# A change to a kernel

A Trainium2 kernel in raw Bass. Each change is traced through the code before it is run; then its result is given, and at the end why.

## The inputs

From the reference program:

~~~python
kernel_name = 'mk_decoder_preln_d4_seqx_r8_7ec63b'
~~~

The reference program's inputs, by name, type and shape:

~~~text
x: float32 [1, 1024, 128]
ctx_1024: float32 [1, 6404, 128]
mask_BxS2_bf1: bool [1, 6404]
mask_Bx1x1xS2_ik0: int32 [1, 1, 1, 6404]
L0_attn_W_Q: float32 [128, 128]
L0_attn_W_K: float32 [128, 128]
L0_attn_W_V: float32 [128, 128]
L0_attn_W_O: float32 [128, 128]
L0_xattn_Wq: float32 [128, 1024]
L0_xattn_bq: float32 [1024]
L0_xattn_Wk: float32 [128, 1024]
L0_xattn_bk: float32 [1024]
L0_xattn_Wv: float32 [128, 1024]
L0_xattn_bv: float32 [1024]
L0_xattn_Wo: float32 [1024, 128]
L0_xattn_bo: float32 [128]
L0_ffn_w1_w: float32 [512, 128]
L0_ffn_w1_s: float32 [512]
L0_ffn_w2_w: float32 [512, 128]
L0_ffn_w2_s: float32 [512]
L0_ffn_h1_w: float32 [512, 512]
L0_ffn_h1_s: float32 [512]
L0_ffn_h2_w: float32 [512, 512]
L0_ffn_h2_s: float32 [512]
L0_ffn_w3_w: float32 [128, 512]
L0_ffn_w3_s: float32 [128]
L1_attn_Wq: float32 [128, 1024]
L1_attn_bq: float32 [1024]
L1_attn_Wk: float32 [128, 1024]
L1_attn_bk: float32 [1024]
L1_attn_Wv: float32 [128, 1024]
L1_attn_bv: float32 [1024]
L1_attn_Wo: float32 [1024, 128]
L1_attn_bo: float32 [128]
L1_xattn_Wq: float32 [128, 128]
L1_xattn_Wkv: float32 [128, 256]
L1_ffn_W1: float32 [512, 128]
L1_ffn_b1: float32 [512]
L1_ffn_W2: float32 [128, 512]
L1_ffn_b2: float32 [128]
L2_attn_W_in: float32 [192, 128]
L2_attn_W_gate: float32 [192, 128]
L2_attn_conv_w: float32 [192, 1, 4]
L2_attn_conv_b: float32 [192]
L2_attn_W_out: float32 [128, 192]
L2_attn_rg_in_w: float32 [192, 192]
L2_attn_rg_in_b: float32 [192]
L2_attn_rg_gate_w: float32 [192, 192]
L2_attn_rg_gate_b: float32 [192]
L2_attn_forget_lambda: float32 [192]
L2_attn_mlp_gate_w: float32 [192, 128]
L2_attn_mlp_up_w: float32 [192, 128]
L2_attn_mlp_down_w: float32 [128, 192]
L2_attn_norm1_w: float32 [128]
L2_attn_norm2_w: float32 [128]
L2_xattn_Wq: float32 [128, 128]
L2_xattn_Wk: float32 [128, 128]
L2_xattn_Wv: float32 [128, 128]
L2_xattn_Wo: float32 [128, 128]
L2_ffn_sim_matrix: float32 [128, 16]
L2_ffn_gates: float32 [16]
L2_ffn_q_proj: float32 [16, 128, 128]
L2_ffn_k_proj: float32 [16, 128, 128]
L2_ffn_v_proj: float32 [16, 128, 128]
L2_ffn_o_proj: float32 [16, 128, 128]
L3_attn_W_Q: float32 [8, 16, 16]
L3_attn_W_K: float32 [8, 16, 16]
L3_attn_W_V: float32 [8, 16, 16]
L3_attn_W_G: float32 [128, 128]
L3_attn_W_O: float32 [128, 128]
L3_attn_gn_weight: float32 [128]
L3_attn_gn_bias: float32 [128]
L3_xattn_Wq: float32 [128, 128]
L3_xattn_bq: float32 [128]
L3_xattn_Wk: float32 [128, 128]
L3_xattn_bk: float32 [128]
L3_xattn_Wv: float32 [128, 128]
L3_xattn_bv: float32 [128]
L3_xattn_Wo: float32 [128, 128]
L3_xattn_bo: float32 [128]
L3_ffn_gate: float32 [128, 8]
L3_ffn_experts_w1: float32 [8, 128, 512]
L3_ffn_experts_w2: float32 [8, 512, 128]
L3_ffn_experts_w3: float32 [8, 128, 512]
~~~

## The kernel

This version passes the check below. Parts that the changes do not touch are left out, as marked.

~~~python
from contextlib import ExitStack
import math
import numpy as np
import concourse.bass as bass
from concourse import mybir
F32 = mybir.dt.float32
BF16 = mybir.dt.bfloat16
I32 = mybir.dt.int32
U32 = mybir.dt.uint32
ALU = mybir.AluOpType
ACT = mybir.ActivationFunctionType
AX = mybir.AxisListType.X
D = 128
S = 1024
HALF = 512
TOK_TILES = S // 128
CHUNK = 512
TPC = CHUNK // 128
# ... lines 19 to 25 left out
    def up(self):
        self.n += 1
        return self.sem, 1
# ... lines 29 to 31 left out
    def at(self, k):
        assert k > 0
        return self.sem, self.base + k
# ... lines 35 to 41 left out
        self.nc, self.ctx, self.semaphores, self.idle, self.tiles = nc, ctx, {}, [], 0
        self.ps = ctx.enter_context(nc.psum_tensor("ps", [128, 8, HALF], F32))
# ... lines 44 to 66 left out
def layer_norm(k, src, dst, tmp, center=True, weight=None, after=None):
    nc, ps, C = k.nc, k.ps, k.consts
# ... lines 69 to 88 left out
    def act():
        for h, sl in enumerate(HALVES):
            if center:
                nc.scalar.wait_ge(*centered.at(h + 1))
            elif after:
# ... lines 94 to 120 left out
    nc, ps = k.nc, k.ps
# ... lines 122 to 136 left out
        for half, sl in enumerate(HALVES):
# ... lines 138 to 148 left out
        for half, sl in enumerate(HALVES):
# ... lines 150 to 154 left out
        for half, sl in enumerate(HALVES):
# ... lines 156 to 160 left out
        for half, sl in enumerate(HALVES):
# ... lines 162 to 166 left out
        for half, sl in enumerate(HALVES):
# ... lines 168 to 170 left out
        for half, sl in enumerate(HALVES):
# ... lines 172 to 174 left out
        for half, sl in enumerate(HALVES):
# ... lines 176 to 179 left out
        for half, sl in enumerate(HALVES):
# ... lines 181 to 184 left out
        for half, sl in enumerate(HALVES):
# ... lines 186 to 191 left out
    nc, ps = k.nc, k.ps
# ... lines 193 to 217 left out
    nc, ps = k.nc, k.ps
# ... lines 219 to 235 left out
        for half, sl in enumerate(HALVES):
# ... lines 237 to 239 left out
        for half, sl in enumerate(HALVES):
# ... lines 241 to 245 left out
        for half, sl in enumerate(HALVES):
# ... lines 247 to 250 left out
        for half, sl in enumerate(HALVES):
# ... lines 252 to 256 left out
def recurrent_block(k, io, X, stack):
    nc, ps = k.nc, k.ps
# ... lines 259 to 295 left out
        for half, sl in enumerate(HALVES):
# ... lines 297 to 299 left out
        for half, sl in enumerate(HALVES):
# ... lines 301 to 303 left out
        for half, sl in enumerate(HALVES):
# ... lines 305 to 310 left out
        for half, sl in enumerate(HALVES):
# ... lines 312 to 315 left out
    def gates_act():
        for half, sl in enumerate(HALVES):
            for m in range(T):
                nc.scalar.wait_ge(*in_mm.at(2 * half + m + 1))
                nc.scalar.copy(u_pad[:, m, K - 1 + sl.start:K - 1 + sl.stop], ps[0:R, 4 + 2 * half + m, :]).then_inc(*u_in.up())
        for half, sl in enumerate(HALVES):
# ... lines 322 to 324 left out
        for half, sl in enumerate(HALVES):
# ... lines 326 to 328 left out
        for half, sl in enumerate(HALVES):
# ... lines 330 to 366 left out
        for half, sl in enumerate(HALVES):
# ... lines 368 to 371 left out
        for half, sl in enumerate(HALVES):
# ... lines 373 to 379 left out
        for half, sl in enumerate(HALVES):
# ... lines 381 to 383 left out
        for half, sl in enumerate(HALVES):
            for m in range(T):
                nc.tensor.matmul(ps[0:R, 2 * half + m, :], lhsT=m_up[:, m * R:(m + 1) * R], rhs=h[:, sl], start=True, stop=True).then_inc(*up_mm.up())
        for half, sl in enumerate(HALVES):
# ... lines 388 to 392 left out
        for half, sl in enumerate(HALVES):
# ... lines 394 to 397 left out
        for half, sl in enumerate(HALVES):
# ... lines 399 to 402 left out
        for half, sl in enumerate(HALVES):
            nc.vector.wait_ge(*down_mm.at(half + 1))
            nc.vector.tensor_tensor(x[:, sl], x[:, sl], ps[:, 4 + 2 * half, :], ALU.add).then_inc(*x_down.up())
        for half, sl in enumerate(HALVES):
# ... lines 407 to 411 left out
def transpose_back(k, src, dst, parts, after, bank):
    nc, ps = k.nc, k.ps
# ... lines 414 to 420 left out
    def act():
        for h, sl in enumerate(HALVES):
            nc.scalar.wait_ge(*turned.at(h + 1))
            nc.scalar.copy(dst[:, sl], ps[0:parts, bank + h, :]).then_inc(*restored.up())
# ... lines 425 to 442 left out
def ffn_experts(k, io, X, stack):
    nc, ps = k.nc, k.ps
# ... lines 445 to 447 left out
     down_mm, weighed, x_added, turned, restored) = k("weights", "expert_in0", "expert_in1", "numbered", "zeroed", "logits_mm", "logits_set", "topped", "step",
# ... lines 449 to 456 left out
    top, both = k.tile(stack, "top", [128, TOK_TILES, 8]), k.tile(stack, "both", [128, TOK_TILES, 2])
# ... lines 458 to 549 left out
    def experts_act():
        for e in range(E):
            for half, sl in enumerate(HALVES):
# ... lines 553 to 558 left out
                if e == 0:
                    nc.scalar.wait_ge(*turned.at(half + 1))
                    nc.scalar.copy(wT[:, sl], ps[0:E, 3, :]).then_inc(*restored.up())
# ... lines 562 to 579 left out
        for half, sl in enumerate(HALVES):
# ... lines 581 to 586 left out
def values_by_token(k, h, w, heads, dv, V, after):
    nc, ps = k.nc, k.ps
    value_mm, values = k("value_mm", "values")
    width = min(HALF, heads * dv)
    per, n = width // dv, heads * dv // width
    def pe():
        for mark in after:
            nc.tensor.wait_ge(*mark)
        for j in range(TOK_TILES):
            for c in range(n):
# ... lines 597 to 599 left out
                nc.tensor.matmul(ps[:, 4 + i % 4, 0:width], lhsT=h[:, j * 128:(j + 1) * 128], rhs=w[:, c * width:(c + 1) * width],
                                 start=True, stop=True).then_inc(*value_mm.up())
    def act():
        for j in range(TOK_TILES):
            for c in range(n):
                i = j * n + c
                nc.scalar.wait_ge(*value_mm.at(i + 1))
                nc.scalar.copy(V[:, j, c * per:(c + 1) * per, 0:dv], ps[:, 4 + i % 4, 0:width].rearrange("p (h d) -> p h d", d=dv)).then_inc(*values.up())
# ... lines 608 to 610 left out
def cosformer(k, io, X, stack):
    nc, ps = k.nc, k.ps
    P, d, PER = 8, 64, 12
    (arrived, table_in, made, table_mm, table_scaled, table_set, qk_mm, q_set, k_set, value_mm, value_set, scored, weighted, weighed, summed, acc_copied,
     sums_mm, sums_step, spread_mm, scaled, out_mm, x_added) = k(
        "weights", "table_in", "made", "table_mm", "table_scaled", "table_set", "qk_mm", "q_set", "k_set", "value_mm", "value_set", "scored", "weighted", "weighed",
# ... lines 617 to 632 left out
    N = P * PER
    def unit(n):
# ... lines 635 to 637 left out
    def constants():
# ... lines 639 to 652 left out
        for half, sl in enumerate(HALVES):
# ... lines 654 to 656 left out
        nc.scalar.copy(table[:], ps[:, 6:8, :].rearrange("p a n -> p (a n)")).then_inc(*table_scaled.up())
# ... lines 658 to 661 left out
    def pe():
# ... lines 663 to 671 left out
        def keys(p):
            b = 4
            if p:
                take(4, k_set.at(p + 1))
            else:
                b = 6
                nc.tensor.wait_ge(*table_scaled.at(1))
            for half, sl in enumerate(HALVES):
                mm = nc.tensor.matmul(ps[:, b + half, :], lhsT=wk[:, p * 128:(p + 1) * 128], rhs=h[:, sl], start=True, stop=True)
            mm.then_inc(*qk_mm.up())
        def values(i, b):
            c, j = i // 4, 2 * (i % 4)
            take(b, value_set.at(i + 1))
            for x in range(2):
                mm = nc.tensor.matmul(ps[:, b + x, :], lhsT=h[:, (j + x) * 128:(j + x + 1) * 128], rhs=wv[:, c * HALF:(c + 1) * HALF], start=True, stop=True)
            mm.then_inc(*value_mm.up())
        def scores(n):
            p, c, kt, q, width = unit(n)
# ... lines 690 to 697 left out
        def products(n):
            p, c, kt, q, width = unit(n)
# ... lines 700 to 704 left out
            if n == 0 or n == PER * P // 2:
                nc.tensor.wait_ge(*value_set.at(4 if n == 0 else 8))
# ... lines 707 to 734 left out
        keys(0)
        for i in range(4):
            values(i, 2 * (i % 2))
        for n in range(N):
# ... lines 739 to 744 left out
            if p + 1 < P and u == 5:
                keys(p + 1)
# ... lines 747 to 760 left out
    def act():
        def copy_out(p, c):
# ... lines 763 to 765 left out
            nc.scalar.copy(Ur[:, p % 2, c, :], ps[:, 6 + c, :]).then_inc(*acc_copied.up())
# ... lines 767 to 782 left out
    def pool():
        for n in range(N):
            p, c, kt, q, width = unit(n)
# ... lines 786 to 794 left out
    def dve():
        def values(i, b):
            c, j = i // 4, 2 * (i % 4)
            nc.vector.wait_ge(*value_mm.at(i + 1))
            sl = slice(c * HALF, (c + 1) * HALF)
            nc.vector.tensor_tensor(V[:, j:j + 2, sl], ps[:, b:b + 2, :], bv[:, sl].unsqueeze(1).to_broadcast([128, 2, HALF]), ALU.add).then_inc(*value_set.up())
# ... lines 801 to 825 left out
        for n in range(N):
            p, c, kt, q, width = unit(n)
# ... lines 828 to 854 left out
def retention(k, io, X, stack):
    nc, ps = k.nc, k.ps
    H, d = 8, 16
    (arrived, made, sets_ready, qk_mm, rotating, q_set, k_set, value_mm, value_set, swish_mm, swished, scored, taken_dve, taken_act, weighed, zeroed,
     out_copied, means_mm, centered, squares, squares_mm, rooted, inverted, normal, out_mm, x_added) = k(
        "weights", "made", "sets_ready", "qk_mm", "rotating", "q_set", "k_set", "value_mm", "value_set", "swish_mm", "swished", "scored", "taken_dve", "taken_act",
# ... lines 861 to 892 left out
    def project_pe():
        nc.tensor.wait_ge(*arrived.all())
        nc.tensor.wait_ge(*made.at(3))
        for half, sl in enumerate(HALVES):
# ... lines 897 to 900 left out
        for j in range(TOK_TILES):
            mm = nc.tensor.matmul(ps[:, 4 + j // 4, (j % 4) * 128:(j % 4 + 1) * 128], lhsT=h[:, j * 128:(j + 1) * 128], rhs=w["W_V"][:], start=True, stop=True)
            if j % 4 == 3:
                mm.then_inc(*value_mm.up())
        for half, sl in enumerate(HALVES):
# ... lines 906 to 908 left out
        for half, sl in enumerate(HALVES):
# ... lines 910 to 922 left out
    def project_act():
        nc.scalar.wait_ge(*made.at(3))
        for part in range(2):
            nc.scalar.wait_ge(*value_mm.at(part + 1))
            src = ps[:, 4 + part, :].rearrange("p (j a g r) -> p j a g r", a=4, g=2, r=d)
            for g in range(2):
                nc.scalar.copy(V[:, 4 * part:4 * part + 4, :, g, 16 * g:16 * g + 16], src[:, :, :, g, :]).then_inc(*value_set.up())
        for half, sl in enumerate(HALVES):
# ... lines 931 to 943 left out
    def pe():
        def scores(n):
# ... lines 946 to 949 left out
            elif n == 2:
                nc.tensor.wait_ge(*value_set.at(4))
# ... lines 952 to 990 left out
        for half, sl in enumerate(HALVES):
            nc.tensor.wait_ge(*normal.at(3 * half + 3))
            nc.tensor.matmul(ps[:, 2 * half, :], lhsT=w["W_O"][:], rhs=O[:, sl], start=True, stop=True).then_inc(*out_mm.up())
    def act():
        def copy_out(half):
            nc.scalar.wait_ge(*weighed.at((second if half == 0 else len(units)) // 2))
            nc.scalar.copy(O[:, HALVES[half]], ps[:, 6 + half, :]).then_inc(*out_copied.up())
# ... lines 998 to 1003 left out
        for n in range(len(units)):
            if not diagonal(n):
# ... lines 1006 to 1008 left out
                nc.scalar.copy(Pr[:, n % 8, :, 0:width(n)], ps[:, 2 * (n % 3):2 * (n % 3) + 2, 0:width(n)]).then_inc(*taken_act.up())
# ... lines 1010 to 1046 left out
        for half, sl in enumerate(HALVES):
# ... lines 1048 to 1053 left out
def softmax_heads(k, Q, K, values, dv, O, heads, causal, heads_in, stack):
    nc, ps = k.nc, k.ps
    scored, shaded, maxed, exp_done, inverse, turned, act_turned, dve_turned, multiplied, out_done, head_in = k(
        "scored", "shaded", "maxed", "exp_done", "inverse", "turned", "act_turned", "dve_turned", "multiplied", "out_done", "head_in")
    N, room = heads * TOK_TILES, Q.shape[1]
# ... lines 1059 to 1117 left out
    def act():
        for n in range(N + 2):
# ... lines 1120 to 1126 left out
            if n >= 2:
                copies(nc.scalar, nc.scalar.copy, True, n - 2, act_turned)
# ... lines 1129 to 1161 left out
        self.mine, self.at, self.but = (k.tile(stack, n, [128, 4]) for n in ("mine", "at", "but"))
# ... lines 1163 to 1189 left out
def causal_attention(k, io, X, stack):
    nc, ps = k.nc, k.ps
# ... lines 1192 to 1194 left out
    maxima_mm, reduced, negated, turned, rows_set, scored, exp_done, selected, weighed, out_copied, zeroed = k(
        "maxima_mm", "reduced", "negated", "turned", "rows_set", "scored", "exp_done", "selected", "weighed", "out_copied", "zeroed")
# ... lines 1197 to 1234 left out
    for b in range(8):
        ms = m_of[b + 1] if b < 7 else []
        n = len(s_of[b])
        for x in range(0, n, 2):
            if x < n - 2:
                plan += [("maxima", m) for m in ms[len(ms) * x // (n - 2):len(ms) * (x + 2) // (n - 2)]]
            elif b < 7:
# ... lines 1242 to 1252 left out
        for half, sl in enumerate(HALVES):
# ... lines 1254 to 1259 left out
        for half, sl in enumerate(HALVES):
# ... lines 1261 to 1273 left out
    def project_act():
        nc.scalar.wait_ge(*sets.ready.at(1))
        for half, sl in enumerate(HALVES):
            nc.scalar.wait_ge(*rotating.at(6 * half + 6))
            nc.scalar.copy(K16[:, sl], raw["k"][:, sl]).then_inc(*k16_set.up())
            for g in range(4):
                nc.scalar.wait_ge(*q_set.at(4 * half + g + 1))
                nc.scalar.copy(Q16[:, g, sl], Qz[:, g, sl]).then_inc(*q16_set.up())
# ... lines 1282 to 1287 left out
    def pe():
# ... lines 1289 to 1348 left out
        for u, (kind, n) in enumerate(plan):
            if kind == "maxima":
                maxima(n, u % 3)
            elif kind == "turn":
# ... lines 1353 to 1373 left out
        for half in range(2):
            nc.tensor.wait_ge(*scaled.at(half + 1))
            nc.tensor.matmul(ps[:, 4 + half, :], lhsT=w["W_O"][:], rhs=On[:, half, :], start=True, stop=True).then_inc(*out_mm.up())
    def act():
        def copy_out(b):
            nc.scalar.wait_ge(*weighed.at(last_unit[b] // 2 + 1))
            nc.scalar.copy(Oc[:, blocks[b][0], blocks[b][1], :], ps[:, 6 + b % 2, :]).then_inc(*out_copied.up())
# ... lines 1381 to 1396 left out
    def dve():
        for u, (kind, n) in enumerate(plan):
# ... lines 1399 to 1414 left out
            elif kind == "turn":
# ... lines 1416 to 1423 left out
        for half, sl in enumerate(HALVES):
# ... lines 1425 to 1431 left out
        for half, sl in enumerate(HALVES):
# ... lines 1433 to 1439 left out
def attention_of_experts(k, io, X, stack):
    nc, ps = k.nc, k.ps
# ... lines 1442 to 1567 left out
        for half in range(2):
# ... lines 1569 to 1578 left out
    def project_act():
# ... lines 1580 to 1583 left out
        for half in range(2):
            nc.scalar.wait_ge(*values_turned.at(half + 1))
            nc.scalar.copy(V[:, 4 * half:4 * half + 4, :], ps[:, 6 + half, :].rearrange("p (j d) -> p j d", d=D)).then_inc(*values.up())
# ... lines 1587 to 1615 left out
        for half, sl in enumerate(HALVES):
# ... lines 1617 to 1621 left out
def cross_1(k, io, X, stack):
    nc, ps, ctx = k.nc, k.ps, k.context
    scale = 1.0 / math.sqrt(D)
    (arrived, zeroed, turned_mm, turned, query_mm, query_out, absorbed_mm, query_set, query16_set, keys16_set, value_mm, value_set, maxima_mm, reduced, least,
     parts_step, rows_mm, rows_set, scored, exp_done, summed, weighed, sums_mm, sums_inverted, scaled, x_added) = k(
        "weights", "zeroed", "turned_mm", "turned", "query_mm", "query_out", "absorbed_mm", "query_set", "query16_set", "keys16_set", "value_mm", "value_set",
# ... lines 1628 to 1664 left out
        for half, sl in enumerate(HALVES):
# ... lines 1666 to 1668 left out
        for half, sl in enumerate(HALVES):
            nc.tensor.wait_ge(*query_out.at(half + 1))
            nc.tensor.matmul(ps[:, half, :], lhsT=wkT[:], rhs=q[:, sl], start=True, stop=True).then_inc(*absorbed_mm.up())
    def query_act():
        nc.scalar.wait_ge(*turned_mm.at(1))
        nc.scalar.copy(wkT[:], ps[:, 6, 0:128]).then_inc(*turned.up())
        for half, sl in enumerate(HALVES):
            nc.scalar.wait_ge(*query_mm.at(half + 1))
            nc.scalar.copy(q[:, sl], ps[:, 4 + half, :]).then_inc(*query_out.up())
        for half, sl in enumerate(HALVES):
            nc.scalar.wait_ge(*query_set.at(half + 1))
            nc.scalar.copy(Q16[:, sl], Q[:, sl]).then_inc(*query16_set.up())
    def query_dve():
        for half, sl in enumerate(HALVES):
# ... lines 1683 to 1687 left out
    def pe():
# ... lines 1689 to 1701 left out
        def values(f):
            if f >= 4:
                nc.tensor.wait_ge(*value_set.at(f - 3))
            for x, t in enumerate(groups[f]):
                mm = nc.tensor.matmul(ps[:, f % 4, x * 128:(x + 1) * 128], lhsT=ctx.t[:, t * 128:(t + 1) * 128], rhs=wv[:], start=True, stop=True)
            mm.then_inc(*value_mm.up())
# ... lines 1708 to 1753 left out
        taken[0] = taken[2] = value_set.at(len(groups))
# ... lines 1755 to 1772 left out
    def act():
        for f, g in enumerate(groups):
            nc.scalar.wait_ge(*value_mm.at(f + 1))
            nc.scalar.copy(V[:, g[0]:g[-1] + 1, :].rearrange("p t e -> p (t e)"), ps[:, f % 4, 0:len(g) * 128]).then_inc(*value_set.up())
        for n in range(2 * U):
            half, u = n // U, n % U
            if n == 0:
                nc.scalar.wait_ge(*rows_mm.at(1))
                nc.scalar.copy(Qa[:, 0, :], ps[:, 4, :]).then_inc(*rows_set.up())
# ... lines 1782 to 1788 left out
            if n == U - 2:
                nc.scalar.wait_ge(*rows_mm.at(2))
                nc.scalar.copy(Qa[:, 1, :], ps[:, 4, :]).then_inc(*rows_set.up())
# ... lines 1792 to 1820 left out
        for half in range(2):
# ... lines 1822 to 1824 left out
        for half, sl in enumerate(HALVES):
# ... lines 1826 to 1837 left out
class Context:
# ... lines 1839 to 1845 left out
        self.t = k.tile(stack, "ctx", [128, self.padded])
# ... lines 1847 to 1849 left out
    def tiles_in(self, c):
        return min(TPC, self.tiles - TPC * c)
    def keys_in(self, c):
        return min(CHUNK, self.n_keys - CHUNK * c)
class MaskedContext:
    def __init__(self, k, io, ctx):
        nc = k.nc
        self.k, self.ctx, self.stack, self.early = k, ctx, ExitStack(), ExitStack()
        mask, n, tiles = io["mask_BxS2_bf1"], ctx.n_keys, ctx.tiles
        full, rest = n // 128, n % 128
        self.spread_in, self.tiles_in, self.padded, self.kept, self.dropped, self.added, self.mean_set, self.replaced, self.step, self.counted, self.bias_set = k.keep(
# ... lines 1861 to 1870 left out
        nc.scalar.dma_start(raw[0:full, :], mask[0:full * 128].rearrange("(c n) -> c n", n=128)).then_inc(*self.tiles_in.dma())
        if rest:
            nc.scalar.dma_start(raw[full:full + 1, 0:rest], mask[full * 128:n].unsqueeze(0)).then_inc(*self.tiles_in.dma())
# ... lines 1874 to 1876 left out
    def count(self):
        k, nc, raw, by_tile, tiles = self.k, self.k.nc, self.raw, self.by_tile, self.n_tiles
        nc.vector.wait_ge(*self.tiles_in.all())
# ... lines 1880 to 1929 left out
    def left(self):
# ... lines 1931 to 1942 left out
        if some:
            self.k.barrier(self.spread_in, self.tiles_in)
        self.early.close()
def cross_0(k, io, X, stack):
    nc, ps, ctx = k.nc, k.ps, k.context
    P, C, KT, d = 8, ctx.chunks, ctx.tiles, 64
    N, LAG = P * C, C + 1
    scale = 1.0 / math.sqrt(d)
    k.masked.left()
    (weights, zeroed, constant_mm, constant_set, reduced, key_mm, value_mm, query_mm, maxima_mm, rows_mm, sums_mm, out_mm, key_set, key_copied, value_set,
     query_set, query_copied, rows_step, rows_set, sums_set, scored, exp_done, weighed, acc_copied, summed0, summed1, inverse_step, x_added) = k(
        "weights", "zeroed", "constant_mm", "constant_set", "reduced", "key_mm", "value_mm", "query_mm", "maxima_mm", "rows_mm", "sums_mm", "out_mm", "key_set",
        "key_copied", "value_set", "query_set", "query_copied", "rows_step", "rows_set", "sums_set", "scored", "exp_done", "weighed", "acc_copied",
# ... lines 1956 to 1964 left out
    Vc = k.tile(stack, "Vc", [128, 3, CHUNK])
# ... lines 1966 to 1979 left out
    head = lambda a: slice(64 * a, 64 * a + 64)
    normed = layer_norm(k, X, h, Ur)
    for e in (nc.tensor, nc.scalar, nc.vector):
        e.wait_ge(*weights.all())
    def turns():
        for g in range(-1, N + LAG + 3):
            j = g - LAG
            yield g, j, (ctx.tiles_in(j % C) if 0 <= j < N else TPC)
    def leads(g):
        return LAG <= g < N - 1 and g % C == C - 1
    def maxima_at(g, s, steps):
        if not 0 <= g < N:
            return []
        if leads(g):
            return [[(g, 0), (g, 1)], [(g, 2), (g, 3), (g, 4)], [(g, 5), (g, 6), (g, 7)], [(g + 1, 0), (g + 1, 1)]][s]
        own = [(g, q) for q in range(2 if leads(g - 1) else 0, 8)]
        return own[len(own) * s // steps:len(own) * (s + 1) // steps]
    def taken_off(i, q):
        if i < C and q in by_act:
            return copied.at(len(by_act) * i + by_act.index(q) + 1)
        return reduced.at((8 - len(by_act)) * min(i, C) + (sum(x not in by_act for x in range(q + 1)) if i < C else 8 * (i - C) + q + 1))
    def others_at(g, s):
        return [(item, p) for item, p in (("queries", query_pair(g, s)), ("first_rows", pair_for(g, s, C, 1)), ("second_rows", pair_for(g, s, C, 2)),
                ("sums", pair_for(g, s, LAG + C, 1)), ("output", weighted_pair(g, s, LAG + C + 4, 1, LAG + C + 2, 2))) if p is not None]
    def maxima_bank(g, s, steps, unit):
# ... lines 2005 to 2011 stand in the diff
    def query_pair(g, s):
        return 0 if (g, s) == (-1, 1) else pair_for(g, s, -2, 1)
    def weighted_pair(g, s, turn, step, last_turn, last_step):
        if (g, s) == (last_turn + C * (P - 1), last_step):
            return P - 1
        p = pair_for(g, s, turn, step)
        return None if p == P - 1 else p
# ... lines 2019 to 2025 stand in the diff
    def seed(engine, copy, t, half, signal):
        p = t // KT
        if t:
            engine.wait_ge(*exp_done.at(2 * (t - 1) + half + 1))
        if t % KT == 0:
            engine.wait_ge(*rows_set.at(2 * p + 2))
        copy(ps[:, 2 * half:2 * half + 2, :], seeds[:, p % 2, half]).then_inc(*signal.up())
    def key_bank(i):
        return 6 if i < LAG else 4
    def pe():
        taken = {0: [], 2: [], 4: [], 6: []}
        def take_banks(b, *when_free):
            for mark in taken[b]:
                nc.tensor.wait_ge(*mark)
            taken[b] = when_free
        def maxima(g, s, steps, unit):
            (i, q), b = unit, maxima_bank(g, s, steps, unit)
            take_banks(b, taken_off(i, q))
            if q == 0:
                nc.tensor.wait_ge(*key_copied.at(i + 1))
                nc.tensor.wait_ge(*query_copied.at(i // C + 1))
            n = ctx.keys_in(i % C) if b == 4 else CHUNK
            for a in range(2):
                mm = nc.tensor.matmul(ps[:, b + a, 0:n], lhsT=Qb[head(a), i // C % 2, q * 128:(q + 1) * 128], rhs=Kb[head(a), i % 2, 0:n], start=True, stop=True)
            mm.then_inc(*maxima_mm.up())
        def scores(j, s, half):
            t, p = KT * (j // C) + TPC * (j % C) + s, j // C
            if s == 0 and half == 0:
                nc.tensor.wait_ge(*key_set.at(j + 1))
                if j % C == 0:
                    nc.tensor.wait_ge(*query_set.at(p + 1))
            nc.tensor.wait_ge(*seeded(t, half))
            taken[2 * half] = [exp_done.at(2 * t + half + 1)]
            sl = HALVES[half]
            for a in range(2):
                mm = nc.tensor.matmul(ps[:, 2 * half + a, :], lhsT=Kr[head(a), j % 16, s * 128:(s + 1) * 128], rhs=Q[head(a), p % 3, sl], start=False, stop=True, skip_group_check=True)
            mm.then_inc(*scored.up())
        def products(t):
            p, kt = t // KT, t % KT
            j = p * C + kt // TPC
            if kt == 0:
                if p:
                    nc.tensor.wait_ge(*acc_copied.at(p))
                else:
                    take_banks(6)
                    nc.tensor.wait_ge(*constant_set.at(1))
                for half in range(2):
                    nc.tensor.matmul(ps[:, 6 + half, :], lhsT=zero_row[:, 0:128], rhs=zero_row[:], start=True, stop=True, skip_group_check=True)
            if kt % TPC == 0:
                nc.tensor.wait_ge(*value_set.at(j + 1))
            for half in range(2):
                nc.tensor.wait_ge(*exp_done.at(2 * t + half + 1))
                for a in range(2):
# ... lines 2079 to 2096 stand in the diff
                    mm = nc.tensor.matmul(ps[:, 5, s * 128:(s + 1) * 128], lhsT=ctx.t[:, at:at + 128], rhs=wv[:, p * 128:(p + 1) * 128], start=True, stop=True)
                mm.then_inc(*value_mm.up())
        def queries(p):
            take_banks(4, query_set.at(p + 1))
            for half, sl in enumerate(HALVES):
                mm = nc.tensor.matmul(ps[:, 4 + half, :], lhsT=wq[:, p * 128:(p + 1) * 128], rhs=h[:, sl], start=True, stop=True)
            mm.then_inc(*query_mm.up())
        def rows(p, half):
            take_banks(4, rows_set.at(2 * p + half + 1))
            nc.tensor.wait_ge(*rows_step.at(p + 1))
            for a in range(2):
                for q in range(4):
                    mm = nc.tensor.matmul(ps[:, 4 + a, q * 128:(q + 1) * 128], lhsT=neg[:, 4 * half + q, a:a + 1].to_broadcast([128, 128]), rhs=k.consts.ident16[:], start=True, stop=True)
            mm.then_inc(*rows_mm.up())
        def sums(p):
            take_banks(4, sums_set.at(p + 1))
            nc.tensor.wait_ge(*summed0.at(KT * (p + 1)))
            nc.tensor.wait_ge(*summed1.at(KT * (p + 1)))
            for half, Ps in enumerate((Ps0, Ps1)):
                for a in range(2):
                    mm = nc.tensor.matmul(ps[head(a), 4 + half, :], lhsT=ones_f[:], rhs=Ps[:, p % 2, a, :], start=True, stop=True)
            mm.then_inc(*sums_mm.up())
        def output(p):
            take_banks(4, x_added.at(p + 1))
            nc.tensor.wait_ge(*inverse_step.at(p + 1 if p < P - 1 else p + 9))
            for half, sl in enumerate(HALVES):
                mm = nc.tensor.matmul(ps[:, 4 + half, :], lhsT=wo[:, p, :], rhs=Ur[:, sl], start=True, stop=True)
            mm.then_inc(*out_mm.up())
        def constant():
            nc.tensor.wait_ge(*zeroed.at(1))
            for t in range(P):
                mm = nc.tensor.matmul(ps[:, 7, 0:1], lhsT=wo[:, t, :], rhs=bv[:, t:t + 1], start=t == 0, stop=t == P - 1)
            mm.then_inc(*constant_mm.up())
        for g, j, steps in turns():
            for s in range(steps):
                if (g, s) == (-1, 1):
                    nc.tensor.wait_ge(*normed[0])
                    nc.tensor.wait_ge(*normed[1])
                if (g, s) == (-1, 2):
                    constant()
                t = KT * (j // C) + TPC * (j % C) + s
                items = maxima_at(g, s, steps)
                others = others_at(g, s)
                last = behind(g, s, steps)
                between = [q for q in items[1:] if q not in last]
                for q in items[:1]:
# ... lines 2143 to 2155 stand in the diff
                for item, p in others:
                    if item in ("first_rows", "second_rows"):
                        rows(p, ("first_rows", "second_rows").index(item))
                    else:
# ... lines 2160 to 2166 stand in the diff
    def act():
        def exponential(j, s, half):
            t = KT * (j // C) + TPC * (j % C) + s
            nc.scalar.wait_ge(*scored.at(2 * t + half + 1))
            if t >= 4:
                nc.scalar.wait_ge(*weighed.at(t - 3))
                if half:
                    nc.scalar.wait_ge(*summed1.at(t - 3))
                else:
                    nc.scalar.wait_ge(*summed0.at(t - 3))
            kt = t % KT
            nc.scalar.activation(Pr[:, t % 4, half].rearrange("p a n -> p (a n)"), ps[:, 2 * half:2 * half + 2, :].rearrange("p a n -> p (a n)"), ACT.Exp,
                                 bias=key_bias[:, kt:kt + 1]).then_inc(*exp_done.up())
        pair = ps[:, 4:6, :].rearrange("p a n -> p (a n)")
        for g, j, steps in turns():
            for s in range(steps):
                for i, q in maxima_at(g, s, steps) if g < C else ():
                    if q in by_act:
                        m, n, b = len(by_act) * g + by_act.index(q), ctx.keys_in(g), maxima_bank(g, s, steps, (i, q))
                        nc.scalar.wait_ge(*maxima_mm.at(8 * g + q + 1))
                        if m >= 4:
                            nc.scalar.wait_ge(*folded.at(m - 3))
                        nc.scalar.copy(moved[:, m % 4, :, 0:n], ps[:, b:b + 2, 0:n]).then_inc(*copied.up())
                if 0 <= j < N:
                    exponential(j, s, 0)
                    exponential(j, s, 1)
                p = query_pair(g, s)
                if p is not None:
                    nc.scalar.wait_ge(*query_mm.at(p + 1))
                    nc.scalar.wait_ge(*bias_scaled.at(1))
                    if p >= 3:
                        nc.scalar.wait_ge(*scored.at(2 * KT * (p - 2)))
                        nc.scalar.wait_ge(*query_copied.at(p - 2))
                    nc.scalar.activation(Q[:, p % 3, :], pair, ACT.Identity, bias=bq_scaled[:, p:p + 1], scale=scale).then_inc(*query_set.up())
                if s == 0 and g + 1 < N:
                    i = g + 1
                    nc.scalar.wait_ge(*key_mm.at(i + 1))
                    if i >= 16:
                        nc.scalar.wait_ge(*scored.at(2 * (KT * ((i - 16) // C) + min(KT, TPC * ((i - 16) % C + 1)))))
                    nc.scalar.activation(Kr[:, i % 16, :], ps[:, key_bank(i), :], ACT.Identity, bias=bk[:, i // C:i // C + 1]).then_inc(*key_set.up())
# ... lines 2207 to 2218 stand in the diff
                    if p:
                        nc.scalar.wait_ge(*out_mm.at(p))
                    nc.scalar.copy(Ur[:], ps[:, 6:8, :].rearrange("p a n -> p (a n)")).then_inc(*acc_copied.up())
                for half in range(2):
                    p = pair_for(g, s, C, 1 + half)
                    if p is not None:
                        nc.scalar.wait_ge(*rows_mm.at(2 * p + half + 1))
                        if p >= 2:
                            nc.scalar.wait_ge(*scored.at(2 * KT * (p - 1)))
                        nc.scalar.copy(seeds[:, p % 2, half], ps[:, 4:6, :]).then_inc(*rows_set.up())
                p = pair_for(g, s, LAG + C, 1)
                if p is not None:
                    nc.scalar.wait_ge(*sums_mm.at(p + 1))
# ... lines 2232 to 2237 stand in the diff
                        seed(nc.scalar, nc.scalar.copy, t + 1, half, seeded_by_act)
    def dve():
        nc.vector.memset(ones_f[:], 1.0)
        nc.vector.memset(zero_row[:], 0.0).then_inc(*zeroed.up())
        nc.vector.tensor_scalar(bq_scaled[:], bq[:], scale, None, ALU.mult).then_inc(*bias_scaled.up())
        nc.gpsimd.memset(red[:, 0], -3e38)
        nc.gpsimd.memset(kept[:], -3e38).then_inc(*folding.up())
        nc.vector.wait_ge(*folding.at(1))
        both = ps[:, 4:6, :]
        waiting = []
        def fold(g, q):
            m, n = len(by_act) * g + by_act.index(q), ctx.keys_in(g)
            nc.vector.wait_ge(*copied.at(m + 1))
            if g:
                nc.vector.wait_ge(*folded.at(m + 1 - len(by_act)))
            into = kept[:, by_act.index(q), :, 0:n]
            nc.vector.tensor_tensor(into, into, moved[:, m % 4, :, 0:n], ALU.max).then_inc(*folded.up())
        def inverse_by_token(p):
            nc.vector.wait_ge(*sums_in.dmas(p + 1))
            nc.vector.reciprocal(sums_by_token[:], sums_by_token[:]).then_inc(*inverted.up())
        def inverse(n):
            p, sl = P - 1, slice(n * 128, (n + 1) * 128)
            nc.vector.wait_ge(*sums_set.at(p + 1))
            nc.vector.reciprocal(over[:, sl], over[:, sl]).then_inc(*inverse_step.up())
        def largest(g, s, steps, unit):
            i, q = unit
# ... lines 2264 to 2271 left out
            b = maxima_bank(g, s, steps, unit)
# ... lines 2273 to 2278 left out
        for g, j, steps in turns():
            for s in range(steps):
                last = behind(g, s, steps)
# ... lines 2282 to 2287 left out
                p = weighted_pair(g, s, LAG + C + 4, 1, LAG + C + 2, 2)
# ... lines 2289 to 2298 left out
                t = KT * (j // C) + TPC * (j % C) + s
                if 0 <= j < N or (j == -1 and s == steps - 1):
                    for half in range(2):
                        after = t + 1 if j >= 0 else 0
                        if (after, half) in dve_seeds:
# ... lines 2304 to 2306 left out
                            elif half == 0 and last:
# ... lines 2308 to 2311 left out
                p = pair_for(g, s, LAG + C + 1, 3)
                if p is not None and p < P - 1:
                    inverse_by_token(p)
                for n in range(8):
                    if pair_for(g, s, LAG + C + (n + 2) // 4, (n + 2) % 4) == P - 1:
                        inverse(n)
                p = weighted_pair(g, s, LAG + C + 3, 1, LAG + C + 2, 1)
# ... lines 2319 to 2352 left out
    def pool():
        for g, j, steps in turns():
            for s in range(steps):
                if 0 <= j < N:
                    t = KT * (j // C) + TPC * (j % C) + s
                    into, src = Ps0[:, j // C % 2], Pr[:, t % 4, 0]
                    nc.gpsimd.wait_ge(*exp_done.at(2 * t + 1))
                    if t % KT == 0:
                        if t >= 2 * KT:
# ... lines 2362 to 2368 left out
                    if t % KT == 0:
                        if t >= 2 * KT:
# ... lines 2371 to 2429 left out
def small_prepare(k, A, X, Q, Kp, stack):
    nc, ps, ctx, io = k.nc, k.ps, k.context, A.io
    C, T = ctx.chunks, ctx.tiles
# ... lines 2433 to 2435 left out
    key_mm, kept, first_set, first_rest, second_set, second_rest, third_set, value_mm, value_out, valid_set, *key_stored = k(
        "key_mm", "kept", "first_set", "first_rest", "second_set", "second_rest", "third_set", "value_mm", "value_out", "valid_set", "key_stored0", "key_stored1", "key_stored2")
# ... lines 2438 to 2445 left out
    key_bank, value_bank = (lambda c: (6, 0)[c % 2]), (lambda c: (7, 1)[c % 2])
# ... lines 2447 to 2453 left out
    def pe():
        nc.tensor.wait_ge(*weights.all())
        for half, sl in enumerate(HALVES):
# ... lines 2457 to 2459 left out
        for c in range(C):
            if c >= 2:
                nc.tensor.wait_ge(*(kept if A.softmax else first_rest).at(c - 1))
            nc.tensor.matmul(ps[:, key_bank(c), :], lhsT=wk[:], rhs=ctx.t[:, c * CHUNK:(c + 1) * CHUNK], start=True, stop=True).then_inc(*key_mm.up())
            if c >= 2:
                nc.tensor.wait_ge(*value_out.at(c - 1))
            for s in range(ctx.tiles_in(c)):
                at = c * CHUNK + s * 128
                mm = nc.tensor.matmul(ps[:, value_bank(c), s * 128:(s + 1) * 128], lhsT=ctx.t[:, at:at + 128], rhs=wv[:], start=True, stop=True)
            mm.then_inc(*value_mm.up())
    def act():
        def second(c):
            nc.scalar.wait_ge(*first_rest.at(c + 1))
            nc.scalar.copy(parts[:, c % 3, 1], rest[:, c % 3]).then_inc(*second_set.up())
        for c in range(C):
            n = ctx.tiles_in(c)
# ... lines 2476 to 2478 left out
            nc.scalar.copy(parts[:, c % 3, 0], Kf[:, c % 3] if A.softmax else ps[:, key_bank(c), :]).then_inc(*first_set.up())
            nc.scalar.wait_ge(*value_mm.at(c + 1))
            nc.scalar.copy(A.V[:, c * TPC:c * TPC + n, :, 0:8], ps[:, value_bank(c), 0:n * 128].rearrange("p (j h d) -> p j h d", h=A.H, d=8)).then_inc(*value_out.up())
# ... lines 2482 to 2484 left out
    def dve():
# ... lines 2486 to 2500 left out
        def key_kept(c):
# ... lines 2502 to 2506 left out
            nc.vector.scalar_tensor_tensor(Kf[:, c % 3], ps[:, key_bank(c), :], bk[:, 0:1], keep[:, sl], ALU.add, ALU.mult).then_inc(*kept.up())
        def without_first(c):
# ... lines 2509 to 2512 left out
            nc.vector.tensor_tensor(rest[:, c % 3], Kf[:, c % 3] if A.softmax else ps[:, key_bank(c), :], parts[:, c % 3, 0], ALU.subtract).then_inc(*first_rest.up())
# ... lines 2514 to 2598 left out
        self.k, self.A, self.X, self.Oc, self.rows, self.last = k, A, X, Oc, 112, 7
# ... lines 2600 to 2650 left out
        v, ps = self.k.nc.vector, self.k.ps
# ... lines 2652 to 2656 left out
        v, X = self.k.nc.vector, self.X
        for half, sl in enumerate(HALVES):
# ... lines 2659 to 2674 left out
        for half, sl in enumerate(HALVES):
# ... lines 2676 to 2684 left out
        for half in range(2):
# ... lines 2686 to 2692 left out
def small_softmax(k, A, X, Q, Kp, stack):
    nc, ps, ctx = k.nc, k.ps, k.context
    P, C, KT = 8, ctx.chunks, ctx.tiles
    N, LAG = P * C, C + 1
    scored, exp_done, weighed, maxima_mm, reduced, copied, folded, moved_back, cleared, rows_step, rows_mm, rows_set, out_copied, out_stored0, out_stored1, zeroed = k(
        "scored", "exp_done", "weighed", "maxima_mm", "reduced", "maxima_copied", "maxima_folded", "moved_back", "cleared", "rows_step", "rows_mm", "rows_set",
        "out_copied", "out_stored0", "out_stored1", "zeroed")
# ... lines 2700 to 2709 left out
    def turns():
        for g in range(N + LAG + 1):
            j = g - LAG
            yield g, j, (ctx.tiles_in(j % C) if 0 <= j < N else TPC)
    def units(i):
        if i < LAG:
            return [(2 * q, 2, (4, 0, 2)[(8 * i + q) % 3]) for q in range(8)]
        sizes = (2, 1, 2, 1, 2, 1, 2, 1, 2, 1, 1) if (i - LAG) % 2 == 0 else (1, 2, 1, 2, 1, 2, 1, 2, 1, 2, 1)
        return [(sum(sizes[:u]), n, 4 if (u + i - LAG) % 2 == 0 else 7) for u, n in enumerate(sizes)]
    def unit_number(i, u):
        return 8 * i + u if i < LAG else 8 * LAG + 11 * (i - LAG) + u
# ... lines 2721 to 2730 left out
    def sp():
        small_rest(k, A, Q, Kp)
        out.sp_weights()
        for p in range(1, P):
            for mark in A.fetched(p - 1):
                nc.sync.wait_ge(*mark)
            if p >= 3:
                nc.sync.wait_ge(*scored.at(2 * KT * (p - 2)))
# ... lines 2739 to 2752 left out
        for half, sl in enumerate(HALVES):
# ... lines 2754 to 2756 left out
    def pe():
        taken = {0: None, 2: None, 4: None, 7: None}
        def take_banks(b, when_free):
            if taken[b]:
                nc.tensor.wait_ge(*taken[b])
            taken[b] = when_free
        def maxima(i, u):
            first, n, b = units(i)[u]
            p = i // C
            take_banks(b, taken_off(i, u))
# ... lines 2767 to 2771 left out
            keys = ctx.keys_in(i % C)
            at = (i % C) * CHUNK
            for item in range(first, first + n):
                q, a = item // 2, item % 2
                mm = nc.tensor.matmul(ps[:, b + item - first, 0:keys], lhsT=Q[head(a), p, q * 128:(q + 1) * 128], rhs=Kp[head(a), p % 3, at:at + keys], start=True, stop=True)
            mm.then_inc(*maxima_mm.up())
        def scores(j, s, half):
            p, kt = j // C, TPC * (j % C) + s
            t = KT * p + kt
            if kt == 0 and half == 0:
                nc.tensor.wait_ge(*rows_set.at(2 * p + 2))
            take_banks(2 * half, exp_done.at(2 * t + half + 1))
# ... lines 2784 to 2786 left out
        def products(t):
            p, kt = t // KT, t % KT
# ... lines 2789 to 2798 left out
        def rows(p):
            nc.tensor.wait_ge(*rows_step.at(3 * p + 3))
            take_banks(4, rows_set.at(2 * p + 2))
# ... lines 2802 to 2806 left out
        for g, j, steps in turns():
            for s in range(steps):
                t = KT * (j // C) + TPC * (j % C) + s
                items = maxima_at(g, s, steps)
                for u in items[:1]:
# ... lines 2812 to 2814 left out
                for u in items[1:2]:
# ... lines 2816 to 2818 left out
                for u in items[2:]:
# ... lines 2820 to 2826 left out
                if j >= 0 and 0 < t <= KT * P and (j < N or s == 0):
# ... lines 2828 to 2831 left out
    def act():
        def bring(g, u):
            first, n, b = units(g)[u]
            m, keys = act_number(g, u), ctx.keys_in(g % C)
# ... lines 2836 to 2838 left out
            nc.scalar.copy(moved[:, m % 4, 0:n, 0:keys], ps[:, b:b + n, 0:keys]).then_inc(*copied.up())
        for g, j, steps in turns():
            for s in range(steps):
                t = KT * (j // C) + TPC * (j % C) + s
                items = list(maxima_at(g, s, steps))
                ours = [u for u in items if g < N and u in act_units(g)]
                for half in range(2):
                    for u in ours:
                        if min(items.index(u), 1) == half:
# ... lines 2848 to 2854 left out
                if s == 1 and g % C == 0 and 0 < g <= N:
                    p = g // C - 1
                    nc.scalar.wait_ge(*rows_mm.at(p + 1))
                    for a in range(2):
                        at = 64 * a + 32
                        nc.scalar.copy(Q[at:at + 2, p, :], ps[at:at + 2, 4:6, :].rearrange("p a n -> p (a n)")).then_inc(*rows_set.up())
                if s == 0 and j > 0 and j % C == 0:
                    p = j // C - 1
                    nc.scalar.wait_ge(*weighed.at(KT * (p + 1)))
                    if p >= 2:
                        nc.scalar.wait_ge(*out_stored[p % 2].dmas(4 * (p // 2)))
                    nc.scalar.copy(Oc[:, p % 2, :], ps[:, 6, :]).then_inc(*out_copied.up())
    def dve():
        waiting = []
        def fold(g, u):
            first, n, b = units(g)[u]
            m, keys = act_number(g, u), ctx.keys_in(g % C)
# ... lines 2872 to 2874 left out
            into = kept[:, by_act.index(u), :, 0:keys]
            if g == 0:
                nc.vector.tensor_copy(into, moved[:, m % 4, 0:n, 0:keys]).then_inc(*folded.up())
            else:
                nc.vector.tensor_tensor(into, into, moved[:, m % 4, 0:n, 0:keys], ALU.max).then_inc(*folded.up())
# ... lines 2880 to 2925 left out
def small_sigmoid(k, A, X, Q, Kp, stack):
    nc, ps, ctx = k.nc, k.ps, k.context
    P, KT = 8, ctx.tiles
    T = P * KT
# ... lines 2930 to 2932 left out
    scored, sigmoid_done, weighed, out_copied, out_stored0, out_stored1, zeroed = k(
        "scored", "sigmoid_done", "weighed", "out_copied", "out_stored0", "out_stored1", "zeroed")
# ... lines 2935 to 2940 left out
    def sp():
        small_rest(k, A, Q, Kp)
        out.sp_weights()
        for p in range(1, P):
            for mark in A.fetched(p - 1):
                nc.sync.wait_ge(*mark)
            if p >= 3:
                nc.sync.wait_ge(*scored.at(unit_of(4 * KT * (p - 2) - 1) + 1))
# ... lines 2949 to 2961 left out
        for half, sl in enumerate(HALVES):
# ... lines 2963 to 2965 left out
    def pe():
        def scores(u):
            if u >= 2:
                nc.tensor.wait_ge(*sigmoid_done.at(u - 1))
            for i in range(first(u), min(first(u + 1), 4 * T)):
                t, half, a = i // 4, i // 2 % 2, i % 2
                p, kt = t // KT, t % KT
# ... lines 2973 to 2975 left out
                if i == 4 * TPC * A.early_chunks:
# ... lines 2977 to 2979 left out
        def products(t):
            p, kt = t // KT, t % KT
# ... lines 2982 to 3013 left out
    def dve():
        nc.vector.memset(zero_row[:], 0.0).then_inc(*zeroed.up())
        for p in range(P):
            nc.vector.wait_ge(*weighed.at(KT * (p + 1)))
# ... lines 3018 to 3070 left out
        X = k.load(ctx, x_in, "X", io["x"])
# ... lines 3072 to 3092 left out
def kernel(**inputs):
# ... lines 3094 to 3096 left out
    for name, a in inputs.items():
# ... lines 3098 to 3117 left out
    def program(counts):
        nc = bacc.Bacc("TRN2", target_bir_lowering=False, num_devices=1)
        io = {n: nc.dram_tensor(n + "_dram", a.shape, mybir.dt.from_np(a.dtype), kind="ExternalInput").ap()
              for n, a in arrays.items()}
# ... lines 3122 to 3127 left out
    r = run_bass_kernel_spmd(nc, [{n + "_dram": a for n, a in arrays.items()}], core_ids=[0])
# ... lines 3129 to 3162 left out
def layout(inputs):
# ... lines 3164 to 3175 left out
    return {n: np.ascontiguousarray(a) for n, a in out.items()}
~~~

## The check

Each version is built for the chip and then run in the instruction-level simulator with its race detector on. The run must end, and the outputs must be finite and agree with the reference within bounds. A version can fail by a data race, a semaphore race, a deadlock, NaN or inf, wrong values, a read of memory that it has not written, or a refusal by the build. The simulator fills memory that was never written with NaN and refuses most reads of bytes that still belong to an earlier tile.

## Change 1, to the kernel above

~~~diff
--- before.py
+++ after.py
@@ -2005,7 +2005,7 @@
         items = maxima_at(g, s, steps)
         if g < LAG:
             return (4, 0, 2)[(8 * g + unit[1]) % 3]
-        return 0 if unit == items[-1] and len(items) > 1 and (s == 0 or others_at(g, s) or len(items) > 2) else 4
+        return 0 if unit == items[-1] and len(items) > 1 and (s in (0, 2) or others_at(g, s) or len(items) > 2) else 4
     def pair_for(g, s, turn, step):
         p = (g - turn) // C
         return p if s == step and (g - turn) % C == 0 and 0 <= p < P else None
@@ -2019,7 +2019,7 @@
     def behind(g, s, steps):
         return [unit for unit in maxima_at(g, s, steps)[1:] if g >= LAG and maxima_bank(g, s, steps, unit) == 0]
     tile_turns = {KT * (j // C) + TPC * (j % C) + s: (g, s, steps) for g, j, steps in turns() for s in range(steps) if 0 <= j < N}
-    dve_seeds = [(t, half) for t in range(P * KT) for half in range(2) if t == 0 or half == (0 if others_at(*tile_turns[t - 1][0:2]) else 1) or half == 0 and behind(*tile_turns[t - 1])]
+    dve_seeds = [(t, half) for t in range(P * KT) for half in range(2) if t == 0 or half == (0 if behind(*tile_turns[t - 1]) else 1)]
     act_seeds = [(t, half) for t in range(P * KT) for half in range(2) if (t, half) not in dve_seeds]
     def seeded(t, half):
         return seeded_by_dve.at(dve_seeds.index((t, half)) + 1) if (t, half) in dve_seeds else seeded_by_act.at(act_seeds.index((t, half)) + 1)
@@ -2079,18 +2079,14 @@
                     at = (kt % TPC) * 128 + 64 * a
                     mm = nc.tensor.matmul(ps[head(a), 6 + half, :], lhsT=Vc[:, j % 3, at:at + 64], rhs=Pr[:, t % 4, half, a, :], start=False, stop=True, skip_group_check=True)
             mm.then_inc(*weighed.up())
-        def keys(i, j):
-            if i < LAG:
-                take_banks(6, key_copied.at(i + 1))
-                if 0 <= j < N:
-                    take_banks(4, value_set.at(j + 1))
-            else:
-                take_banks(4, *([key_copied.at(i + 1)] if i < N else []), *([value_set.at(j + 1)] if 0 <= j < N else []))
+        def keys(i):
             if i < N:
+                take_banks(key_bank(i), key_copied.at(i + 1))
                 p, c = i // C, i % C
                 nc.tensor.matmul(ps[:, key_bank(i), :], lhsT=wk[:, p * 128:(p + 1) * 128], rhs=masked[:, c * CHUNK:(c + 1) * CHUNK], start=True, stop=True).then_inc(*key_mm.up())
         def values(j):
             if 0 <= j < N:
+                take_banks(4, value_set.at(j + 1))
                 p, c = j // C, j % C
                 for s in range(ctx.tiles_in(c)):
                     at = c * CHUNK + s * 128
@@ -2143,13 +2139,13 @@
                     maxima(g, s, steps, q)
                 if 0 <= j < N:
                     scores(j, s, 0)
-                if s == 0 or others or g < LAG:
+                if s in (0, 2) or others or g < LAG:
                     for q in between:
                         maxima(g, s, steps, q)
                 if 0 <= j < N:
                     scores(j, s, 1)
                 if s == 0:
-                    keys(g + 1, j + 1)
+                    keys(g + 1)
                 elif not others and g >= LAG:
                     for q in between:
                         maxima(g, s, steps, q)
@@ -2160,7 +2156,7 @@
                         {"queries": queries, "sums": sums, "output": output}[item](p)
                 for q in last:
                     maxima(g, s, steps, q)
-                if s == 0:
+                if s == 2:
                     values(j + 1)
                 if 0 <= j and 0 < t <= KT * P and (j < N or s == 0):
                     products(t - 1)
@@ -2207,12 +2203,6 @@
                     if i >= 2:
                         nc.scalar.wait_ge(*maxima_mm.at(8 * (i - 1)))
                     nc.scalar.activation(Kb[:, i % 2, :], ps[:, key_bank(i), :], ACT.Identity, bias=bk[:, i // C:i // C + 1]).then_inc(*key_copied.up())
-                if s == 0 and 0 <= j + 1 < N:
-                    n = 128 * ctx.tiles_in((j + 1) % C)
-                    nc.scalar.wait_ge(*value_mm.at(j + 2))
-                    if j + 1 >= 3:
-                        nc.scalar.wait_ge(*weighed.at(KT * ((j - 2) // C) + min(KT, TPC * ((j - 2) % C + 1))))
-                    nc.scalar.copy(Vc[:, (j + 1) % 3, 0:n], ps[:, 5, 0:n]).then_inc(*value_set.up())
                 p = pair_for(g, s, LAG + C, 0)
                 if p is not None:
                     nc.scalar.wait_ge(*weighed.at(KT * (p + 1)))
@@ -2232,6 +2222,12 @@
                     if p:
                         nc.scalar.wait_ge(*inverse_step.at(p))
                     nc.scalar.copy(over[:], pair).then_inc(*sums_set.up())
+                if s == 2 and 0 <= j + 1 < N:
+                    n = 128 * ctx.tiles_in((j + 1) % C)
+                    nc.scalar.wait_ge(*value_mm.at(j + 2))
+                    if j + 1 >= 3:
+                        nc.scalar.wait_ge(*weighed.at(KT * ((j - 2) // C) + min(KT, TPC * ((j - 2) % C + 1))))
+                    nc.scalar.copy(Vc[:, (j + 1) % 3, 0:n], ps[:, 5, 0:n]).then_inc(*value_set.up())
                 t = KT * (j // C) + TPC * (j % C) + s
                 for half in range(2):
                     if 0 <= j < N and (t + 1, half) in act_seeds:
~~~

### Trace

1. The diff, hunk by hunk.
- `maxima_bank`: from `g >= LAG`, step 2 joins step 0 in sending the last unit to banks 0-1.
- `dve_seeds`: for t > 0 exactly one half goes to the vector engine, half 0 if `behind(...)` is non-empty, else half 1; `act_seeds` is the complement.
- `keys`: drops its second argument and takes only `key_bank(i)`; `values` now takes pair 4 itself.
- PE loop: `between` runs before `scores(j, s, 1)` at steps 0 and 2; `keys(g + 1)` stays at step 0.
- PE loop: `values(j + 1)` moves from step 0 to step 2.
- ACT, two hunks: the copy of bank 5 into `Vc` moves from step 0 to step 2, after the rows and sums copies and before the seeds.

2. Does every turn that must produce values reach step 2? `turns()` gives `ctx.tiles_in(j % C)` steps for real j, and 4 for j = -1. Only the last chunk can be short. Unchanged code places `second_rows` at `pair_for(g, s, C, 2)`. For p = 1, g = 2C and j = C - 1, so that turn is exactly a short-chunk turn, and `rows_set.at(2 * p + 2)` depends on its step 2. The version that passes therefore has at least 3 steps there. First trip: g = C, j = -1, 4 steps, `values(0)` at step 2. Last: j = N - 2 produces N - 1, and j = N - 1 asks for N, which the guard `0 <= j < N` skips. The ACT copy has the matching condition `0 <= j + 1 < N`. Counts on `value_mm` and `value_set` stay one per chunk.

3. Are the values ready in time? `products` of tile 0 of chunk j+1 waits `value_set.at(j + 1)` in its own numbering and is issued as `products(t - 1)` at step 1 of the next turn. The matmul and its copy are queued at step 2 of the turn before. For the slot `(j + 1) % 3`, the old contents are chunk j-2. The copy keeps its wait on `weighed` up to the end of chunk j-2, and the last product of that chunk was issued at step 0 of turn j-1. That closes the `Vc` reuse.

4. Bank pair 4. At g = C, step 0, `keys(C + 1)` has i = LAG, so bank 4: it waits the marks in `taken[4]` and leaves `key_copied.at(i + 1)`. At step 1 `first_rows` waits for that. At step 2 `second_rows` leaves `rows_set`, and `values(0)` waits it through `take_banks(4, value_set.at(j + 1))`. The next maxima on 4 wait `value_set`.
The removed waits: old `keys` left both `key_copied` and `value_set`; each now has its own take. For i >= N, old `keys` still took pair 4 on behalf of values, and now `values` does so. For i < LAG, j + 1 is at most -1, so the removed branch did nothing. Bank 6 is still taken through `key_bank(i)` = 6. No writer of 4 or 5 is left without a take.

5. Could the move close a cycle between PE and ACT? Take a short turn with 3 steps, g = 2C, step 2. PE: first maxima on bank 4, scores 0, scores 1, `second_rows` on 4, the last maxima on 0, values on 4, products. ACT: exponentials 0 and 1, the rows copy, the value copy, then the seed. `values` needs `rows_set`, which ACT raises before it waits `value_mm`. The last maxima needs `exp_done` of half 0, also earlier on ACT. Without `second_rows`, as long as `g < N`, values waits `reduced` of the first unit, whose vector reduction depends on a maxima already issued. The other items at step 2 are only the final output at g = N + LAG + 2, where no values remain. `queries`, `first_rows` and `sums` sit at step 1. The ACT copy does not precede anything that `values` needs.

6. New use of banks 0-1 at step 2. With 8 units over 4 steps, step 2 holds units 4 and 5; unit 5 now returns bank 0. `behind` lists it, so PE issues it after both scores, with `take_banks(0, ...)` waiting `exp_done`. Next, `scores(t + 1, 0)` uses `start=False` on seeded data. The Trainium skill's PSUM page says a matmul that starts a group clears the whole bank's bits and sets them only on the columns written, so a narrow write would make later scores overwrite the seed. `n = ctx.keys_in(i % C) if b == 4 else CHUNK` writes all 512 columns of both banks, so the bits are set again. That closes the accumulation question.

7. Is the seed ordered after the reduction of that unit? `behind` non-empty puts (t+1, 0) in `dve_seeds`, on the engine that reduces. The lines inside that branch are left out; the visible `elif half == 0 and last:` handles `last` when half 0 is seeded there. The existing step 0 turns use the same branch with the same values of `half` and `last`. `largest` gets its bank from `maxima_bank`, which follows the change.

8. Seeds moved between engines. A step 0 that is behind without others formerly seeded both halves on the vector engine; half 1 now goes to ACT, as in turns with others. For others without behind, for example g = N, step 2, half 0 moves to ACT. `seed` waits `exp_done` for its half and `rows_set.at(2 * p + 2)` at the head of a pair, and ACT copies the second rows before the seed in the same step. Without behind no maxima touch bank 0 in that step, and earlier ones are ordered through seed, scores and `exp_done`. Both lists are sorted by (t, half), as the loops emit them, so `.index(...) + 1` matches. t = 0 remains with the vector engine for both halves.

9. `between` at step 2. With two units the second is in `last`, so it is empty. In a `leads(g)` turn step 2 has units 5, 6, 7: 7 was already on bank 0, and 6 now comes before scores 1, waiting for the reduction of 5. `scores(j, s, 1)` needs a seed from the previous step, so that reduction does not wait on it. Step 3 there, units (g+1, 0) and (g+1, 1), is unaltered; its keys were made at step 0. No cycle appears.

10. Weighing: the riskiest new access is the step 2 maxima in banks 0-1 between exponential and reseed, closed by `half == (0 if behind(*tile_turns[t - 1]) else 1)` with the full `CHUNK` width. The moved values are closed by `take_banks(4, value_set.at(j + 1))`. What remains is the left-out vector order. The forecast is that the version passes.

Verdict before the run: it passes the check (chance of passing: 86 in 100).

### Result

The version failed with a data race.

~~~text
PsumBankConflict: PSUM bank conflict (core 0): DVE READ(ps) and the earlier Activation READ(ps) both use PSUM bank 0, partitions 0-31, and nothing orders them: the earlier instruction is Activation instruction #417 and engine DVE is only synchronized with Activation instructions through #416.
Prior Instruction I-11821 : ACT Activation wait:S[sums_inverted_20]>=45 out=[dt.float32@Pr_72_set+4096:[[8192, 128], [1, 1024]]] in=[dt.float32@ps_set:[[4096, 128], [1, 1024]], dt.float32@key_bias_14_set+46:[[51, 128], [1, 1]], 1, 0] func=ActivationFunctionType.Exp  update:S[out_copied_20]++1
Current Instruction I-16844 : DVE TensorReduce wait:S[q_set_20]>=216 out=[dt.float32@red_77_set+402:[[416, 128], [13, 2]]] in=[dt.float32@ps_set:[[4096, 128], [512, 2], [1, 260]]] op=AluOpType.max axis=AxisListType.X  update:S[weights_20]++1
~~~

## Trying a fix

The DVE wait for 216 on `q_set_20` is likely `maxima_mm.at(208)` over a base of 8: unit (25, 7), whose last chunk has 260 keys. ACT #417 has bias column 46, so t = 46, j = 11, g = 25, s = 2. There `items` is (25, 5), (25, 6), (25, 7), and `between` is (25, 6). The change's `if s in (0, 2) ...` issues it before `scores(j, s, 1)`. The unchanged `elif not others and g >= LAG` issues it again, because only `s == 0` escapes that branch. The second copy makes increment 208, before unit 7 waits `exp_done.at(93)`, so DVE reads banks 0-1 without that order. The two branches must exclude each other. Excluding step 2 in the `elif` keeps the new order and restores one increment per unit.

~~~diff
--- before.py
+++ after.py
@@ -2147,5 +2147,5 @@
                 if s == 0:
                     keys(g + 1)
-                elif not others and g >= LAG:
+                elif s != 2 and not others and g >= LAG:
                     for q in between:
                         maxima(g, s, steps, q)
~~~

Each unit is issued once again, so increment 208 of `maxima_mm` belongs to (25, 7), behind PE's wait on `exp_done.at(93)`; DVE inherits that order, and later counts no longer drift. Steps 1 and 3 keep their branch, and step 0 still makes keys. The patch adds no wait or space. The remaining risk is a fault hidden after turn 25, in left-out vector lines or the moved value copies; earlier turns already ran with those moves, so passing is likely. Chance of passing: 90 in 100.

The patched version passed the check.

The run bears out that the doubled unit was the fault. It does not test the base of 8 or the left-out `largest` wait, both of which the try guessed at, and the patched version was not run on a chip. "only `s == 0` escapes that branch" is false: `not others and g >= LAG` also lets out steps with other work and turns before `LAG`. The patch cures the fault, adds no order and gives up no part of the change. The printed lines show no second place.

## Why change 1 failed

The rule is that each maxima unit must raise `maxima_mm` exactly once, because readers wait by unit number: the visible ACT wait is `maxima_mm.at(8 * g + q + 1)`, and the vector wait is likely of that form. Before the change, `s == 0 or others or g < LAG` and, past the `if s == 0:`, `not others and g >= LAG` excluded each other, which kept the count. For a wait for at least a count, one extra increment made before the producer's own lets the reader pass before that producer. A chip would be harmed too: the Trainium skill's PSUM page counts simultaneous ScalarE and VectorE reads of one bank and quadrant as a collision, and the reduction can read bank 0 before unit 7's maxima are written.

The trace in hindsight. Step 9 went wrong. It found the right turn, "In a `leads(g)` turn step 2 has units 5, 6, 7", and said "6 now comes before scores 1", as if the unit had been moved. The later loop over `between` stands unchanged in the same hunk. Evaluating both conditions at s = 2 with `others` empty would have shown two calls of `maxima` for one unit.

Step 5 says that without `second_rows` `values` waits for `reduced` of the first unit; in a `leads(g)` turn the last unit on bank 4 at step 2 is unit 6, so it waits for that one, though no cycle follows. Step 2 counted `value_mm` and `value_set`, but no step recounted `maxima_mm`. Step 10 named the right region, the step 2 maxima in banks 0-1, but rested its closure on seeds and width, which do not protect the reduction once the count runs one ahead. Step 6's ordering holds for the matmul, and reaches its reader only through a correct count. The left-out vector order, which step 10 kept as the remaining risk, needed no edit in the patched version.

To carry over. When a change widens one of two conditions that share out the same work, evaluate both for every step and count the calls per unit. One repeated matmul that carries an increment puts its semaphore one ahead, and a later wait can pass before its own producer.
